# A change to a kernel

A Trainium2 kernel in raw Bass. Each change is traced through the code before it is run; then its result is given, and at the end why.

## The kernel

This version passes the check below.

~~~python
from contextlib import ExitStack
import concourse.bass as bass
from concourse import mybir
P = 128
QUAD = 32
WHOLE = 10
PE_TAKES = {"whole": 1.4, "group": 0.45, "fill": 1.1, "tiles": 0.33, "layer1": 2.6, "layer2": 1.75, "layer3": 0.45}
HANDS_TAKE = {"whole": 2.3, "group": 0.5, "fill": 0.35, "tiles": 0.55, "layer1": 0.6, "layer2": 0.4, "layer3": 0.3}
PACKING = 2.3
HAND_OVER = 0.25
GATHER, FIRST_LANDING = 1.038, 4.9
FIRST_TABLE, PREPARED = 7.75, 13.6
def plan_steps(ahead, n_whole, groups, n_chunks, n_fills):
    streams = [
        [("group", n) for n in range(len(groups))],
        [("fill", (c, f)) for c in range(n_chunks) for f in range(n_fills)],
        [(step, c) for c in range(n_chunks) for step in ("tiles", "layer1", "layer2", "layer3")],
        [("whole", (k, h)) for k in range(n_whole) for h in range(2)],
    ]
    gathers = [sum(end - first for _, first, end in groups[:n + 1]) for n in range(len(groups))]
    never = float("inf")
    now, hands = 0.0, PREPARED
    done = {}
    prepared = {(k, h): FIRST_TABLE + (PREPARED - FIRST_TABLE) * k / (ahead - 1) for k in range(ahead) for h in range(2)}
    plan, banks, half_done = [], [], False
    def ready(step, x):
        if step == "group":
            return never if half_done else FIRST_LANDING + GATHER * gathers[x]
        if step == "whole":
            return prepared[x]
        bank_free = done[banks[-2]] if step in ("fill", "tiles") and len(banks) > 1 else 0.0
        if step == "fill":
            needed = [("group", n) for n, (c, _, _) in enumerate(groups) if c == x[0]]
            if x[0] > 0:
                needed.append(("whole", (n_whole - 1, 1)))
        elif step == "tiles":
            needed = [("fill", (x, n_fills - 1))] + [("layer1", x - 1)] * (x > 0)
        else:
            needed = [({"layer1": "tiles", "layer2": "layer1", "layer3": "layer2"}[step], x)]
        return max([bank_free] + [done.get(s, never) for s in needed])
    while any(streams):
        best = min((stream for stream in streams if stream), key=lambda stream: max(now, ready(*stream[0])))
        step, x = best.pop(0)
        now = max(now, ready(step, x)) + PE_TAKES[step]
        if step == "whole":
            half_done = x[1] == 0
            done[step, x] = now + HAND_OVER + HANDS_TAKE["group"]
            if x[0] + ahead < n_whole:
                hands += HANDS_TAKE[step]
                prepared[x[0] + ahead, x[1]] = hands + HAND_OVER
        else:
            free = now if step == "group" else max(now, hands)
            done[step, x] = free + HANDS_TAKE[step] + 2 * HAND_OVER
            if step != "group":
                hands = free + HANDS_TAKE[step] + HAND_OVER
            if step == "fill" and x[1] == n_fills - 1:
                hands += PACKING
                done["fill", x] += PACKING
        if step in ("fill", "tiles"):
            banks.append((step, x))
        plan.append((step, x, round(now, 1)))
    return [(step, x) for step, x, _ in plan], plan
def slot_order(row_counts):
    small = sorted(range(len(row_counts)), key=lambda f: (row_counts[f], f))[:WHOLE]
    return sorted(small) + [f for f in range(len(row_counts)) if f not in small]
def pair_places(n_slots, at):
    places = []
    for j in range(1, n_slots, 2):
        places.append((j, at, j + 1))
        at += 2 * (j + 1)
    return places, at
def dlrm_tower_kernel(nc, dense, ids, ids_whole, tables, w1, b1, w2, b2, w3, out):
    F32, F32R, I32 = mybir.dt.float32, mybir.dt.float32r, mybir.dt.int32
    ALU, ACT = mybir.AluOpType, mybir.ActivationFunctionType
    NF = len(tables)
    NG = NF - WHOLE
    B, NDENSE = dense.shape
    H1, H2 = w2.shape
    CHUNKS = B // P
    T1, T2 = H1 // P, H2 // P
    SQ = P // QUAD
    NQ = P // SQ
    TG = 4
    GROUPS = [(c, first, min(first + TG, NF)) for c in range(CHUNKS)
              for first in range(WHOLE if c else 0, NF, TG)]
    B1 = B - P
    ROWBUFS = 2
    TABLEBUFS = 3
    PARTBUFS = 3
    AHEAD = PARTBUFS - 1
    FILLG = 8
    FILLS = NQ // FILLG
    TROWS = tables[0].shape[0]
    BLOCKS = -(-TROWS // P)
    TP = TROWS // BLOCKS
    assert all(t.shape[0] == TROWS for t in tables[:WHOLE]) and TP * BLOCKS == TROWS
    PLACES, NPACKED = pair_places(NF, NDENSE)
    KT = -(-NPACKED // P)
    KSIZE = [min(P, NPACKED - k * P) for k in range(KT)]
    HALF = T1 // 2
    assert HALF == T2 == 2 and NF <= QUAD and NF % 2 == 1
    ACT_BLOCKS = 2
    DVE_BLOCKS = BLOCKS - ACT_BLOCKS
    HALVES = [list(range(h * DVE_BLOCKS // 2, (h + 1) * DVE_BLOCKS // 2)) + [DVE_BLOCKS + h] for h in range(2)]
    assert ACT_BLOCKS == 2 and DVE_BLOCKS % 2 == 0
    plan = plan_steps(AHEAD, WHOLE, GROUPS, CHUNKS, FILLS)[0]
    turns = [(step, x[0] if step == "whole" else x) for step, x in plan
             if step == "group" or step == "whole" and x[1] == 1]
    def groups_of(c):
        return [n for n in range(len(GROUPS)) if GROUPS[n][0] == c]
    turn_at = {t: n for n, t in enumerate(turns)}
    fills = [(step, x) for step, x in plan if step in ("fill", "tiles")]
    fill_at = {t: n for n, t in enumerate(fills)}
    with ExitStack() as ctx:
        def sb(name, shape, dt=F32):
            return ctx.enter_context(nc.sbuf_tensor(name, shape, dt))
        def psum(name, shape):
            return ctx.enter_context(nc.psum_tensor(name, shape, F32))
        def sem(name):
            return ctx.enter_context(nc.semaphore(name))
        ids_sb = sb("ids_sb", [P, NF + (CHUNKS - 1) * NG], I32)
        ident = sb("ident", [P, P])
        rows = sb("rows", [P, ROWBUFS, NF, P])
        rows_t = sb("rows_t", [P, CHUNKS, P, QUAD])
        ids_wide = sb("ids_wide", [TP, TABLEBUFS, B1], I32)
        row_no = sb("row_no", [TP, BLOCKS])
        minus_row_no = sb("minus_row_no", [TP, BLOCKS])
        distance = sb("distance", [TP, ACT_BLOCKS, B1])
        table_sb = sb("table_sb", [TP, TABLEBUFS, BLOCKS * P])
        table_hi = sb("table_hi", [TP, PARTBUFS, BLOCKS * P], F32R)
        table_lo = sb("table_lo", [TP, PARTBUFS, BLOCKS * P], F32R)
        onehot = sb("onehot", [TP, PARTBUFS, BLOCKS, B1], F32R)
        prods = sb("prods", [P, NF, NQ])
        packed = sb("packed", [P, CHUNKS, NPACKED])
        packed_t = sb("packed_t", [P, KT, P])
        w1_sb = sb("w1_sb", [P, KT, H1])
        w2_sb = sb("w2_sb", [P, T1, H2])
        w3_sb = sb("w3_sb", [P, T2])
        b1_sb = sb("b1_sb", [P, T1])
        b2_sb = sb("b2_sb", [P, T2])
        h1_sb = sb("h1_sb", [P, T1, P])
        h2_sb = sb("h2_sb", [P, T2, P])
        y_sb = sb("y_sb", [1, B])
        turned_ps = [psum(f"turned_ps{i}", [P, TG, P]) for i in range(2)]
        ids_ps = [psum(f"ids_ps{i}", [P, B]) for i in range(2)]
        SPLIT_J = 1 + B // QUAD
        DVE_PLACES = [x for x in PLACES if x[0] < SPLIT_J]
        ACT_PLACES = [x for x in PLACES if x[0] >= SPLIT_J]
        prod_ps = [psum(f"prod_ps{i}", [P, 4, P]) for i in range(2)]
        mlp_ps = [psum("mlp_ps_dve", [P, 4, P]), psum("mlp_ps_act", [P, 4, P])]
        def flip_ps(c, i):
            return mlp_ps[i][:].rearrange("p a b -> p (a b)") if c == 0 else ids_ps[i][:]
        def mlp_bank(c, i):
            return turned_ps[i] if c == CHUNKS - 1 else mlp_ps[i]
        def h1_ps(c, t):
            return mlp_bank(c, t // HALF)[:, t % HALF, :]
        def h2_ps(c, u):
            return mlp_bank(c, u)[:, HALF, :]
        def y_ps(c):
            return mlp_bank(c, 0)[0:1, HALF + 1, :]
        ids_in = sem("ids_in")
        ids_wide_in = [sem(f"ids_wide_in{k}") for k in range(WHOLE)]
        table_in = [sem(f"table_in{k}") for k in range(WHOLE)]
        layer_in = sem("layer_in")
        ident_zero = sem("ident_zero")
        ident_ready = sem("ident_ready")
        row_no_ready = sem("row_no_ready")
        minus_row_no_ready = sem("minus_row_no_ready")
        pads_ready = sem("pads_ready")
        gathered = [sem(f"gathered_c{c}_s{first}") for c, first, _ in GROUPS]
        ids_placed = sem("ids_placed")
        hi_made = sem("hi_made")
        lo_made = sem("lo_made")
        distance_made = sem("distance_made")
        dve_onehot = sem("dve_onehot")
        act_onehot = sem("act_onehot")
        onehot_used = sem("onehot_used")
        turned = sem("turned")
        turn_copied = sem("turn_copied")
        filled = sem("filled")
        dve_fill = sem("dve_fill")
        act_fill = sem("act_fill")
        flipped = sem("flipped")
        dve_packed = sem("dve_packed")
        act_packed = sem("act_packed")
        tiles_copied = sem("tiles_copied")
        layer1 = sem("layer1")
        dve_h1 = sem("dve_h1")
        act_h1 = sem("act_h1")
        layer2 = sem("layer2")
        dve_h2 = sem("dve_h2")
        act_h2 = sem("act_h2")
        layer3 = sem("layer3")
        y_copied = sem("y_copied")
        y_out = sem("y_out")
        LAYER_IN = 16 * 6
        def wait(eng, semaphore, value):
            if value > 0:
                eng.wait_ge(semaphore, value)
        def bank(step, x):
            return prod_ps[fill_at[step, x] % 2]
        def fill_bank(x):
            return bank("fill", x)[:].rearrange("p a b -> p (a b)")[:, 0:FILLG * QUAD].rearrange(
                "p (m j) -> p m j", j=QUAD)
        def bank_free(eng, step, x):
            n = fill_at[step, x] - 2
            if n >= 0:
                before, y = fills[n]
                if before == "tiles":
                    eng.wait_ge(tiles_copied, y + 1)
                else:
                    eng.wait_ge((dve_fill, act_fill)[y[1] % 2], FILLS // 2 * y[0] + y[1] // 2 + 1)
        block = ctx.enter_context(nc.Block())
        @block.sync
        def _(sp):
            sp.dma_start(ids_sb[:], ids).then_inc(ids_in, 16)
            for k in range(WHOLE):
                if k >= TABLEBUFS:
                    sp.wait_ge(lo_made, k - TABLEBUFS + 1)
                    sp.wait_ge(ids_placed, k - TABLEBUFS + 1)
                    sp.wait_ge(distance_made, ACT_BLOCKS * (k - TABLEBUFS + 1))
                sp.dma_start(ids_wide[:, k % TABLEBUFS, :],
                             ids_whole[k:k + 1, :].to_broadcast([TP, B1])).then_inc(ids_wide_in[k], 16)
                sp.dma_start(table_sb[:, k % TABLEBUFS, :],
                             tables[k].rearrange("(p b) d -> p (b d)", b=BLOCKS)).then_inc(table_in[k], 16)
                if k == 4:
                    sp.dma_start(w1_sb[:], w1.rearrange("(k p) n -> p k n", p=P)).then_inc(layer_in, 16)
                    sp.dma_start(w2_sb[:], w2.rearrange("(t p) n -> p t n", p=P)).then_inc(layer_in, 16)
                    sp.dma_start(w3_sb[:], w3).then_inc(layer_in, 16)
                    sp.dma_start(b1_sb[:], b1).then_inc(layer_in, 16)
                    sp.dma_start(b2_sb[:], b2).then_inc(layer_in, 16)
                    sp.dma_start(packed[:, :, 0:NDENSE],
                                 dense.rearrange("(c p) k -> p c k", p=P)).then_inc(layer_in, 16)
            sp.wait_ge(y_copied, CHUNKS)
            sp.dma_start(out.rearrange("(a b) o -> a (b o)", a=1), y_sb[:]).then_inc(y_out, 16)
            sp.wait_ge(y_out, 16)
        @block.gpsimd
        def _(pool):
            nc.gpsimd.iota(row_no[:], pattern=[[1, BLOCKS]], base=0, channel_multiplier=BLOCKS,
                           allow_small_or_imprecise_dtypes=True).then_inc(row_no_ready, 1)
            nc.gpsimd.memset(ident[:], 0.0).then_inc(ident_zero, 1)
            pool.wait_ge(ident_zero, 1)
            nc.gpsimd.affine_select(out=ident[:], in_=ident[:], compare_op=ALU.not_equal, fill=1.0, base=0,
                                    pattern=[[-1, P]], channel_multiplier=1).then_inc(ident_ready, 1)
            pool.wait_ge(ids_in, 16)
            column = 0
            for n, (c, first, end) in enumerate(GROUPS):
                if c >= ROWBUFS:
                    pool.wait_ge(turned, 1 + max(m for m, (c1, first1, _) in enumerate(GROUPS)
                                                 if c1 == c - ROWBUFS and first1 < end))
                for slot in range(first, end):
                    nc.gpsimd.indirect_dma_start(
                        out=rows[:, c % ROWBUFS, slot, :], out_offset=None, in_=tables[slot][:, :],
                        in_offset=bass.IndirectOffsetOnAxis(ap=ids_sb[:, column:column + 1], axis=0)
                    ).then_inc(gathered[n], 16)
                    column += 1
        @block.tensor
        def _(pe):
            def turn_bank(n):
                if n >= 2:
                    pe.wait_ge(turn_copied, n - 1)
                return turned_ps[n % 2]
            def whole(x):
                k, h = x
                ps = turn_bank(turn_at["whole", k])
                pe.wait_ge(hi_made, k + 1)
                pe.wait_ge(lo_made, k + 1)
                for b in HALVES[h]:
                    if b < DVE_BLOCKS:
                        pe.wait_ge(dve_onehot, DVE_BLOCKS * k + b + 1)
                    else:
                        pe.wait_ge(act_onehot, ACT_BLOCKS * k + b - DVE_BLOCKS + 1)
                    for part in (table_hi, table_lo):
                        last = nc.tensor.matmul(
                            ps[:].rearrange("d a b -> d (a b)")[:, 0:B1],
                            part[:, k % PARTBUFS, b * P:(b + 1) * P], onehot[:, k % PARTBUFS, b, :],
                            start=(b == HALVES[0][0] and part is table_hi),
                            stop=(b == HALVES[1][-1] and part is table_lo))
                    last.then_inc(onehot_used, 1)
            def group(n):
                c, first, end = GROUPS[n]
                ps = turn_bank(turn_at["group", n])
                pe.wait_ge(gathered[n], 16 * (end - first))
                for slot in range(first, end):
                    last = nc.tensor.transpose(ps[:, slot - first, :], rows[:, c % ROWBUFS, slot, :], ident[:])
                last.then_inc(turned, 1)
            def fill(x):
                c, f = x
                if f == 0:
                    needed = [turn_at["group", n] for n in groups_of(c)]
                    if c > 0:
                        needed.append(turn_at["whole", WHOLE - 1])
                    pe.wait_ge(turn_copied, 1 + max(needed))
                bank_free(pe, "fill", x)
                for k in range(FILLG):
                    m = FILLG * f + k
                    for s in range(SQ):
                        sample = rows_t[:, c, SQ * m + s, :]
                        last = nc.tensor.matmul(fill_bank(x)[QUAD * s:QUAD * (s + 1), k, :], sample, sample,
                                                start=True, stop=True)
                last.then_inc(filled, 1)
            def tiles(c):
                bank_free(pe, "tiles", c)
                pe.wait_ge(dve_packed, c + 1)
                pe.wait_ge(act_packed, c + 1)
                if c == 0:
                    pe.wait_ge(layer_in, LAYER_IN)
                for k in range(KT):
                    last = nc.tensor.transpose(bank("tiles", c)[0:KSIZE[k], k, :],
                                               packed[:, c, k * P:k * P + KSIZE[k]], ident[:])
                last.then_inc(filled, 1)
            def layer1_(c):
                if c < CHUNKS - 1:
                    wait(pe, act_h2, c)
                    wait(pe, y_copied, c)
                else:
                    pe.wait_ge(turn_copied, len(turns))
                pe.wait_ge(tiles_copied, c + 1)
                for t in range(T1):
                    for k in range(KT):
                        last = nc.tensor.matmul(h1_ps(c, t), w1_sb[0:KSIZE[k], k, t * P:(t + 1) * P],
                                                packed_t[0:KSIZE[k], k, :], start=(k == 0), stop=(k == KT - 1))
                    if t % HALF == HALF - 1:
                        last.then_inc(layer1, 1)
            def layer2_(c):
                pe.wait_ge(dve_h1, c + 1)
                pe.wait_ge(act_h1, c + 1)
                for u in range(T2):
                    for t in range(T1):
                        last = nc.tensor.matmul(h2_ps(c, u), w2_sb[:, t, u * P:(u + 1) * P], h1_sb[:, t, :],
                                                start=(t == 0), stop=(t == T1 - 1))
                    last.then_inc(layer2, 1)
            def layer3_(c):
                pe.wait_ge(dve_h2, c + 1)
                pe.wait_ge(act_h2, c + 1)
                for u in range(T2):
                    last = nc.tensor.matmul(y_ps(c), w3_sb[:, u:u + 1], h2_sb[:, u, :],
                                            start=(u == 0), stop=(u == T2 - 1))
                last.then_inc(layer3, 1)
            pe.wait_ge(ident_ready, 1)
            pe.wait_ge(pads_ready, 1)
            steps = {"whole": whole, "group": group, "fill": fill, "tiles": tiles,
                     "layer1": layer1_, "layer2": layer2_, "layer3": layer3_}
            for step, x in plan:
                steps[step](x)
        def copy_fill(copy, x):
            samples = slice(x[1] * FILLG, (x[1] + 1) * FILLG)
            return copy(prods[:, 1:NF, samples].rearrange("p j m -> p m j"), fill_bank(x)[:, :, 1:NF])
        def copy_pairs(copy, c, i, j, at, width):
            first = QUAD * (j - (1, SPLIT_J)[i])
            return copy(packed[:, c, at:at + 2 * width].rearrange("p (a i) -> p a i", a=2),
                        flip_ps(c, i)[:, first:first + 2 * QUAD].rearrange("p (j i) -> p j i", i=QUAD)[:, :, 0:width])
        @block.vector
        def _(dve):
            def fill(x):
                c, f = x
                if f == 0:
                    wait(dve, flipped, 2 * c)
                if f % 2 == 0:
                    dve.wait_ge(filled, fill_at["fill", x] + 1)
                    copy_fill(nc.vector.tensor_copy, x).then_inc(dve_fill, 1)
                if f == FILLS - 1:
                    pack(c)
            def flip(c, i, first, end):
                at = QUAD * (first - (1, SPLIT_J)[i])
                nc.vector.transpose(flip_ps(c, i)[:, at:at + QUAD * (end - first)],
                                    prods[:, first:end, :].rearrange("p j m -> p (j m)")).then_inc(flipped, 1)
            def pack(c):
                dve.wait_ge(dve_fill, FILLS // 2 * (c + 1))
                dve.wait_ge(act_fill, FILLS // 2 * (c + 1))
                if c == 1:
                    dve.wait_ge(dve_onehot, DVE_BLOCKS * WHOLE)
                elif c > 1:
                    dve.wait_ge(act_packed, c)
                    dve.wait_ge(dve_packed, c)
                flip(c, 1, SPLIT_J, NF)
                flip(c, 0, 1, SPLIT_J)
                dve.wait_ge(flipped, 2 * c + 2)
                for place in DVE_PLACES:
                    last = copy_pairs(nc.vector.tensor_copy, c, 0, *place)
                last.then_inc(dve_packed, 1)
            def layer1_(c):
                wait(dve, layer2, 2 * c)
                dve.wait_ge(layer1, 2 * c + 1)
                for t in range(HALF):
                    last = nc.vector.tensor_scalar(h1_sb[:, t, :], h1_ps(c, t), b1_sb[:, t:t + 1], 0.0,
                                                   ALU.add, ALU.max)
                last.then_inc(dve_h1, 1)
            def layer2_(c):
                wait(dve, layer3, c)
                dve.wait_ge(layer2, T2 * c + 1)
                nc.vector.tensor_scalar(h2_sb[:, 0, :], h2_ps(c, 0), b2_sb[:, 0:1], 0.0,
                                        ALU.add, ALU.max).then_inc(dve_h2, 1)
            def layer3_(c):
                dve.wait_ge(layer3, c + 1)
                nc.vector.tensor_copy(y_sb[:, c * P:(c + 1) * P], y_ps(c)).then_inc(y_copied, 1)
            nc.vector.memset(rows_t[:, :, :, NF:QUAD].rearrange("d c b f -> d (c b) f"), 0.0).then_inc(pads_ready, 1)
            dve.wait_ge(row_no_ready, 1)
            def rest(k):
                dve.wait_ge(hi_made, k + 1)
                dve.wait_ge(table_in[k], 16)
                wait(dve, onehot_used, BLOCKS * (k - PARTBUFS + 1))
                nc.vector.tensor_tensor(table_lo[:, k % PARTBUFS, :], table_sb[:, k % TABLEBUFS, :],
                                        table_hi[:, k % PARTBUFS, :].bitcast(F32), ALU.subtract).then_inc(lo_made, 1)
            def onehots(k, h):
                dve.wait_ge(ids_placed, k + 1)
                for b in HALVES[h][:-1]:
                    nc.vector.tensor_scalar(onehot[:, k % PARTBUFS, b, :], ids_ps[k % 2][0:TP, 0:B1], row_no[:, b:b + 1],
                                            None, ALU.is_equal).then_inc(dve_onehot, 1)
            def whole(x):
                k, h = x[0] + AHEAD, x[1]
                if k < WHOLE:
                    if h == 0:
                        rest(k)
                    onehots(k, h)
            onehots(0, 0)
            rest(0)
            onehots(0, 1)
            for k in range(1, AHEAD):
                rest(k)
                onehots(k, 0)
                onehots(k, 1)
            steps = {"whole": whole, "fill": fill,
                     "layer1": layer1_, "layer2": layer2_, "layer3": layer3_}
            for step, x in plan:
                if (step, x) == ("fill", (0, 0)):
                    dve.wait_ge(layer_in, LAYER_IN)
                if step in steps:
                    steps[step](x)
        @block.scalar
        def _(act):
            def whole(x):
                k, h = x
                if k + AHEAD < WHOLE:
                    if h == 0:
                        split(k + AHEAD)
                    onehots(k + AHEAD, h)
                if h == 1:
                    act.wait_ge(onehot_used, BLOCKS * (k + 1))
                    nc.scalar.copy(rows_t[:, 1:, :, k].rearrange("d c b -> d (c b)"),
                                   turned_ps[turn_at["whole", k] % 2][:].rearrange("d a b -> d (a b)")[:, 0:B1]
                                   ).then_inc(turn_copied, 1)
            def group(n):
                c, first, end = GROUPS[n]
                act.wait_ge(turned, n + 1)
                nc.scalar.copy(rows_t[:, c, :, first:end],
                               turned_ps[turn_at["group", n] % 2][:, 0:end - first, :].rearrange("d f b -> d b f")
                               ).then_inc(turn_copied, 1)
            def split(k):
                act.wait_ge(ids_wide_in[k], 16)
                wait(act, dve_onehot, DVE_BLOCKS * (k - 1))
                nc.scalar.copy(ids_ps[k % 2][0:TP, 0:B1], ids_wide[:, k % TABLEBUFS, :]).then_inc(ids_placed, 1)
                act.wait_ge(table_in[k], 16)
                wait(act, onehot_used, BLOCKS * (k - PARTBUFS + 1))
                nc.scalar.copy(table_hi[:, k % PARTBUFS, :], table_sb[:, k % TABLEBUFS, :]).then_inc(hi_made, 1)
            def onehots(k, h):
                if h == 0:
                    wait(act, act_onehot, ACT_BLOCKS * k)
                    for i in range(ACT_BLOCKS):
                        b = DVE_BLOCKS + i
                        nc.scalar.activation(distance[:, i, :], ids_wide[:, k % TABLEBUFS, :], ACT.Abs,
                                             bias=minus_row_no[:, b:b + 1]).then_inc(distance_made, 1)
                act.wait_ge(distance_made, ACT_BLOCKS * k + h + 1)
                nc.scalar.activation(onehot[:, k % PARTBUFS, DVE_BLOCKS + h, :], distance[:, h, :], ACT.Relu,
                                     bias=1.0, scale=-1.0).then_inc(act_onehot, 1)
            def fill(x):
                c, f = x
                if f == 0:
                    wait(act, flipped, 2 * c)
                if f % 2 == 1:
                    act.wait_ge(filled, fill_at["fill", x] + 1)
                    copy_fill(nc.scalar.copy, x).then_inc(act_fill, 1)
                if f == FILLS - 1:
                    act.wait_ge(flipped, 2 * c + 1)
                    for place in ACT_PLACES:
                        last = copy_pairs(nc.scalar.copy, c, 1, *place)
                    last.then_inc(act_packed, 1)
            def tiles(c):
                wait(act, layer1, 2 * c)
                act.wait_ge(filled, fill_at["tiles", c] + 1)
                for k in range(KT):
                    last = nc.scalar.copy(packed_t[0:KSIZE[k], k, :], bank("tiles", c)[0:KSIZE[k], k, :])
                last.then_inc(tiles_copied, 1)
            def layer1_(c):
                wait(act, layer2, 2 * c)
                act.wait_ge(layer1, 2 * c + 2)
                for t in range(HALF, T1):
                    last = nc.scalar.activation(h1_sb[:, t, :], h1_ps(c, t), ACT.Relu, bias=b1_sb[:, t:t + 1])
                last.then_inc(act_h1, 1)
            def layer2_(c):
                wait(act, layer3, c)
                act.wait_ge(layer2, T2 * c + 2)
                nc.scalar.activation(h2_sb[:, 1, :], h2_ps(c, 1), ACT.Relu, bias=b2_sb[:, 1:2]).then_inc(act_h2, 1)
            act.wait_ge(row_no_ready, 1)
            nc.scalar.activation(minus_row_no[:], row_no[:], ACT.Identity, scale=-1.0).then_inc(minus_row_no_ready, 1)
            act.wait_ge(minus_row_no_ready, 1)
            for k in range(AHEAD):
                split(k)
                onehots(k, 0)
                onehots(k, 1)
            steps = {"whole": whole, "group": group, "fill": fill, "tiles": tiles, "layer1": layer1_, "layer2": layer2_}
            for n, (step, x) in enumerate(plan):
                if step == "fill" and x == (0, 0):
                    act.wait_ge(layer_in, LAYER_IN)
                if step in steps:
                    steps[step](x)
def kernel(**inputs):
    import numpy as np
    import concourse.bacc as bacc
    from concourse.bass_utils import run_bass_kernel_spmd
    a = {k: np.asarray(v) for k, v in inputs.items()}
    B, NF = a["ids"].shape
    order = slot_order([a[f"tbl_{f}"].shape[0] for f in range(NF)])
    ids = a["ids"][:, order].reshape(B // P, P // QUAD, QUAD, NF).transpose(0, 2, 1, 3).reshape(B // P, P, NF)
    n_dense = a["dense_ctx"].shape[1]
    places, n_packed = pair_places(NF, n_dense)
    n_rows = a["W_top1"].shape[0]
    w1 = np.zeros((-(-n_packed // P) * P, a["W_top1"].shape[1]), a["W_top1"].dtype)
    for first, at, width in places:
        for j in (first, first + 1):
            for i in range(j):
                lo, hi = sorted((order[i], order[j]))
                w1[at + (j - first) * width + i] = a["W_top1"][hi * (hi - 1) // 2 + lo]
    w1[:n_dense] = a["W_top1"][n_rows - n_dense:]
    arrays = {
        "dense": a["dense_ctx"],
        "ids": np.ascontiguousarray(np.concatenate([ids[0]] + [ids[c][:, WHOLE:] for c in range(1, B // P)], axis=1)),
        "ids_whole": np.ascontiguousarray(ids[1:, :, :WHOLE].transpose(2, 0, 1).reshape(WHOLE, B - P)),
        "w1": w1, "w2": a["W_top2"],
        "w3": np.ascontiguousarray(a["W_top3"].reshape(-1, P).T),
        "b1": np.ascontiguousarray(a["b_top1"].reshape(-1, P).T),
        "b2": np.ascontiguousarray(a["b_top2"].reshape(-1, P).T),
        **{f"tbl_{f}": a[f"tbl_{f}"] for f in range(NF)},
    }
    nc = bacc.Bacc("TRN2", target_bir_lowering=False, num_devices=1)
    ap = {k: nc.dram_tensor(f"in_{k}", v.shape, mybir.dt.from_np(v.dtype), kind="ExternalInput").ap()
          for k, v in arrays.items()}
    out = nc.dram_tensor("out_y", (B, 1), mybir.dt.float32, kind="ExternalOutput").ap()
    dlrm_tower_kernel(nc, ap["dense"], ap["ids"], ap["ids_whole"], [ap[f"tbl_{f}"] for f in order],
                      ap["w1"], ap["b1"], ap["w2"], ap["b2"], ap["w3"], out)
    r = run_bass_kernel_spmd(nc, [{f"in_{k}": v for k, v in arrays.items()}], core_ids=[0])
    return r.results[0]["out_y"]
~~~

## The check

Each version is built for the chip and then run in the instruction-level simulator with its race detector on. The run must end, and the outputs must be finite and agree with the reference within bounds. A version can fail by a data race, a semaphore race, a deadlock, NaN or inf, wrong values, a read of memory that it has not written, or a refusal by the build. The simulator fills memory that was never written with NaN and refuses most reads of bytes that still belong to an earlier tile. The race detector takes semaphore waits and drains, with what follows from them, as order. Queue order serves between TensorE's matmuls and transposes, except in the row-tile case below; on another engine it does not order a compute instruction's write after an earlier compute instruction's read, whatever the distance. It also counts as data races, when nothing orders them, two engines on one PSUM bank and 32-partition quadrant, reads included; two matmuls from different row tiles of one tiling mode into one bank and quadrant; and two Pool instructions in which different Q7 cores both read or both write the same 16 partitions, the cores being counted from each operand's start partition. A wait on an engine's compute instruction covers its earlier compute instructions. Most reads of SBUF or PSUM bytes last written under another tensor's name are refused, padding included.

## Change 1, to the kernel above

~~~diff
--- before.py
+++ after.py
@@ -8,6 +8,7 @@
 HANDS_TAKE = {"whole": 2.3, "group": 0.5, "fill": 0.35, "tiles": 0.55, "layer1": 0.6, "layer2": 0.4, "layer3": 0.3}
 PACKING = 2.3
 HAND_OVER = 0.25
+FINAL_MARGIN = 1.5
 GATHER, FIRST_LANDING = 1.038, 4.9
 FIRST_TABLE, PREPARED = 7.75, 13.6
 def plan_steps(ahead, n_whole, groups, n_chunks, n_fills):
@@ -38,8 +39,15 @@
         else:
             needed = [({"layer1": "tiles", "layer2": "layer1", "layer3": "layer2"}[step], x)]
         return max([bank_free] + [done.get(s, never) for s in needed])
+    final = FIRST_LANDING + GATHER * gathers[-1] + FINAL_MARGIN
+    def start(stream):
+        step, x = stream[0]
+        at = max(now, ready(step, x))
+        if step in ("layer1", "layer2") and x < n_chunks - 1 and streams[1] and at + PE_TAKES[step] > final:
+            return never
+        return at
     while any(streams):
-        best = min((stream for stream in streams if stream), key=lambda stream: max(now, ready(*stream[0])))
+        best = min((stream for stream in streams if stream), key=start)
         step, x = best.pop(0)
         now = max(now, ready(step, x)) + PE_TAKES[step]
         if step == "whole":
@@ -143,7 +151,7 @@
         y_sb = sb("y_sb", [1, B])
         turned_ps = [psum(f"turned_ps{i}", [P, TG, P]) for i in range(2)]
         ids_ps = [psum(f"ids_ps{i}", [P, B]) for i in range(2)]
-        SPLIT_J = 1 + B // QUAD
+        SPLIT_J = 13
         DVE_PLACES = [x for x in PLACES if x[0] < SPLIT_J]
         ACT_PLACES = [x for x in PLACES if x[0] >= SPLIT_J]
         prod_ps = [psum(f"prod_ps{i}", [P, 4, P]) for i in range(2)]
@@ -323,13 +331,16 @@
                     if t % HALF == HALF - 1:
                         last.then_inc(layer1, 1)
             def layer2_(c):
-                pe.wait_ge(dve_h1, c + 1)
-                pe.wait_ge(act_h1, c + 1)
-                for u in range(T2):
-                    for t in range(T1):
+                for t in range(T1):
+                    if t < HALF:
+                        pe.wait_ge(dve_h1, HALF * c + t + 1)
+                    else:
+                        pe.wait_ge(act_h1, HALF * c + t - HALF + 1)
+                    for u in range(T2):
                         last = nc.tensor.matmul(h2_ps(c, u), w2_sb[:, t, u * P:(u + 1) * P], h1_sb[:, t, :],
                                                 start=(t == 0), stop=(t == T1 - 1))
-                    last.then_inc(layer2, 1)
+                        if t == T1 - 1:
+                            last.then_inc(layer2, 1)
             def layer3_(c):
                 pe.wait_ge(dve_h2, c + 1)
                 pe.wait_ge(act_h2, c + 1)
@@ -383,9 +394,8 @@
                 wait(dve, layer2, 2 * c)
                 dve.wait_ge(layer1, 2 * c + 1)
                 for t in range(HALF):
-                    last = nc.vector.tensor_scalar(h1_sb[:, t, :], h1_ps(c, t), b1_sb[:, t:t + 1], 0.0,
-                                                   ALU.add, ALU.max)
-                last.then_inc(dve_h1, 1)
+                    nc.vector.tensor_scalar(h1_sb[:, t, :], h1_ps(c, t), b1_sb[:, t:t + 1], 0.0,
+                                            ALU.add, ALU.max).then_inc(dve_h1, 1)
             def layer2_(c):
                 wait(dve, layer3, c)
                 dve.wait_ge(layer2, T2 * c + 1)
@@ -485,8 +495,8 @@
                 wait(act, layer2, 2 * c)
                 act.wait_ge(layer1, 2 * c + 2)
                 for t in range(HALF, T1):
-                    last = nc.scalar.activation(h1_sb[:, t, :], h1_ps(c, t), ACT.Relu, bias=b1_sb[:, t:t + 1])
-                last.then_inc(act_h1, 1)
+                    nc.scalar.activation(h1_sb[:, t, :], h1_ps(c, t), ACT.Relu,
+                                         bias=b1_sb[:, t:t + 1]).then_inc(act_h1, 1)
             def layer2_(c):
                 wait(act, layer3, c)
                 act.wait_ge(layer2, T2 * c + 2)
~~~

### Trace

1. The diff, hunk by hunk.
   - `FINAL_MARGIN = 1.5`: a planning constant.
   - `plan_steps`: a `start` key that makes `layer1`/`layer2` of a chunk before the last unattractive while fills remain, if the step would end after `final`. It alters the order of the plan that PE, DVE and ACT share.
   - `SPLIT_J = 13` in place of `1 + B // QUAD`: touches `flip_ps` columns, `DVE_PLACES`, `ACT_PLACES`.
   - PE `layer2_`: `t` becomes the outer loop. Waits become per tile on `dve_h1` and `act_h1`. Touches `h2_ps` banks and `layer2`.
   - DVE `layer1_`: one `dve_h1` increment per tile.
   - ACT `layer1_`: one `act_h1` increment per tile.

2. The planner. Can `start` choose a step whose dependency is not yet planned, giving a deadlock? It returns `never` only for streams[2] heads `layer1`/`layer2`, and only while `streams[1]` holds fills. Fills need `group` steps and, for c > 0, `("whole", (n_whole - 1, 1))`; neither needs a layer step. A group is `never` only when `half_done`, and then the second half of the whole table has a finite time. The bank term uses `done[banks[-2]]`, which is set once the step is planned. Some finite candidate therefore exists until the fills are exhausted, and after that `start` stops returning `never` for layers. Closed.

3. Deferring layers in the plan. `tiles` of chunk x still follows `layer1` of x-1 in its own stream, so `wait(act, layer1, 2 * c)` names increments planned earlier. The last chunk's `pe.wait_ge(turn_copied, len(turns))` comes after the last fill, which comes after every turn. `bank_free` indexes the actual `fills` list, so it follows any order. Chunk 0 flips into `mlp_ps`, chunks above it into `ids_ps`. So fills of chunks 1 and later running before `layer1` of chunk 0 do not write the banks that `layer1` of chunk 0 will fill. `packed` has a slice per chunk. `prods` is guarded by `wait(dve, flipped, 2 * c)` and its ACT twin. Closed.

4. `SPLIT_J = 13`. It is odd, so the pairs (1,2) to (11,12) go to DVE and (13,14) onward to ACT; no pair straddles. DVE flips use 32 * (13 - 1) = 384 columns. ACT flips use 32 * (NF - 13) columns. The second fits a 512-column bank if NF is at most 29; the printed lines fix only that NF is odd and at most 32. For 27 slots it is 14 * 32 = 448. `flip`, `copy_pairs` and the place lists all use the same name, so they agree. With NF = 31 it would be 576 columns, but the value of NF is not printed; this stays a small doubt.

5. Semaphore counts for h1. HALF = 2, T1 = 4. DVE increments `dve_h1` twice per chunk: 1, 2 for chunk 0, 3, 4 for chunk 1. PE waits `HALF * c + t + 1`: for c = 0, 1 and 2; for c = 1, 3 and 4. ACT increments `act_h1` twice, and PE waits `HALF * c + t - HALF + 1`: t = 2 gives 1, t = 3 gives 2 for c = 0. For a last chunk c = 3 both reach 7 and 8. Each semaphore has one incrementing engine. No other line waits on them. The counts match.

6. `layer2` increments. At t = 3 PE issues u = 0 with an increment, then u = 1 with an increment: two per chunk. DVE waits `T2 * c + 1`, ACT `T2 * c + 2`, so each waits for its own u. A wait on PE's later instruction covers earlier ones. Closed.

7. Accumulation groups. Two groups, u = 0 and u = 1, are now open together. `h2_ps(c, u)` is `mlp_bank(c, u)[:, HALF, :]`, so u = 0 lies in bank 0 and u = 1 in bank 1. The Trainium skill's PSUM page says a `first_mm` clears bits over its whole bank and written quadrants, not data. Different banks do not disturb each other, and the h1 data keep their bytes. The sums are sound.

8. Who else is in those banks when PE starts `layer2_`? For c = 0, `h1_ps(0, 0)` and `h1_ps(0, 1)` are tiles 0 and 1 of `mlp_ps[0]`; `h1_ps(0, 2)` and `h1_ps(0, 3)` are tiles 0 and 1 of `mlp_ps[1]`. h2 goes to tile 2 of each. All span 128 partitions, hence every quadrant.
   - Trip t = 0: PE passes `pe.wait_ge(dve_h1, 1)` after DVE's first `tensor_scalar`. DVE then runs its second, reading `h1_ps(0, 1)` in bank 0. PE writes `h2_ps(0, 0)` in bank 0. Does anything order them? The second DVE increment, value 2, is waited for only at t = 1, after this write. Nothing does.
   - Still t = 0, u = 1: PE writes `h2_ps(0, 1)` in bank 1. No `act_h1` wait has been issued; the first stands at t = 2. ACT's two activations read `h1_ps(0, 2)` and `h1_ps(0, 3)` in that bank. Their start depends only on `layer1` reaching 2, and PE does not wait for them.

9. Could another wait close it? The DVE side waits `dve.wait_ge(layer1, 2 * c + 1)`, which orders PE's earlier matmuls before the reads, not the reads before later matmuls. ACT's wait does likewise. The removed pair `dve_h1 >= c + 1` and `act_h1 >= c + 1`, with one increment on the last tile, had been what kept both banks empty of readers before the first h2 write. The PSUM page states that any two engines on one bank and quadrant collide even at different columns. The last chunk has the same pattern in `turned_ps`.

10. Weighing. The planner, counts and accumulation flags hold; the NF width doubt is conditional. The unordered PE write against DVE and ACT reads in one bank exists on every chunk and every schedule, with h2 columns distinct from h1 columns but bank and quadrants shared. The values could well come out right in simulation, yet the race detector counts such a pair. The forecast is a data race of the PSUM bank kind, met at the first `layer2` step.

Verdict before the run: it fails with a data race (chance of passing: 4 in 100).

### Result

The version failed with a data race.

~~~text
PsumBankConflict: PSUM bank conflict (core 0): PE WRITE(mlp_ps_dve) and the earlier DVE READ(mlp_ps_dve) both use PSUM bank 6, partitions 0-31, and nothing orders them: the earlier instruction is DVE instruction #93 and engine PE is only synchronized with DVE instructions through #92.
Prior Instruction I-1611 : DVE TensorScalarPtr out=[dt.float32@h1_sb_set+128:[[512, 128], [1, 128]]] in=[dt.float32@mlp_ps_dve_set+128:[[512, 128], [1, 128]], dt.float32@b1_sb_set+1:[[4, 128], [1, 1]], 0] op0=AluOpType.add reverse0=False op1=AluOpType.max reverse1=False apply_transpose=False is_tensor_scalar_addr=False is_scalar_tensor_tensor=False is_tensor_tensor_scan=False negate_second_output=False  update:S[dve_h1]++1
Current Instruction I-1034 :  PE Matmult wait:S[dve_h1]>=1 out=[dt.float32@mlp_ps_dve_set+256:[[512, 128], [1, 128]]] in=[dt.float32@h1_sb_set:[[512, 128], [1, 128]], dt.float32@w2_sb_set:[[1024, 128], [1, 128]]] start_tensor_calc=True stop_tensor_calc=False tile_size=(128, 128) tile_position=(0, 0) 
~~~

## Trying a fix

Step 8 found it: DVE #93 still reads tile 1 of `mlp_ps_dve` (bank 6) while PE, synchronized through #92 by `dve_h1` >= 1, writes tile 2. The last chunk's h2 needs `mlp_ps`, idle by then; earlier chunks lack spare banks and need both readers finished.

~~~diff
--- before.py
+++ after.py
@@ -164,5 +164,5 @@
             return mlp_bank(c, t // HALF)[:, t % HALF, :]
         def h2_ps(c, u):
-            return mlp_bank(c, u)[:, HALF, :]
+            return mlp_ps[u][:, HALF, :]
         def y_ps(c):
             return mlp_bank(c, 0)[0:1, HALF + 1, :]
@@ -332,4 +332,7 @@
                         last.then_inc(layer1, 1)
             def layer2_(c):
+                if c < CHUNKS - 1:
+                    pe.wait_ge(dve_h1, HALF * (c + 1))
+                    pe.wait_ge(act_h1, HALF * (c + 1))
                 for t in range(T1):
                     if t < HALF:
~~~

Earlier chunks write h2 only after both h1 readers finish. The last chunk keeps its per-tile waits, with h1 in `turned_ps` and h2 in `mlp_ps`. Its first `dve_h1` wait covers DVE's earlier y copy, and `layer3_` of the preceding chunk already waited for `act_h2`. The counts are reachable and no PSUM is added. The remaining risk is a hidden fault in the new plan order or in `SPLIT_J`; a pass is likely. Chance of passing: 88 in 100.

The patched version passed the check.

The run confirms the bank fault gone in the simulator; the patched version was not run on a chip. It cures the fault, but chunks before the last give up their per-tile overlap. The cause's "need both readers finished" is too strong: u = 0 needs only DVE's reads finished, if u = 1 is delayed. "The last chunk's h2 needs `mlp_ps`" is likewise a choice: such an order could stay in `turned_ps`. No hunk was tested alone.

## Why change 1 failed

The rule stands in the check's text and on the Trainium skill's PSUM page: two engines on one bank and quadrant need order, whatever the columns. Before the change, one increment on each engine's last h1 tile, awaited ahead of every h2 matmul, protected these lines. By that page, accesses that overlap on a chip raise `PSUM_COLLISION`, and colliding reads mostly return wrong data.

The trace in hindsight. The forecast was right, and steps 8 and 9 decided it. Step 8's second conflict, ACT's reads against the u = 1 write, is not in the message, but the code shows it; the patched version removes it with the early `act_h1` wait, or in the last chunk with the separate bank. Step 4's doubt over NF = 31 did not come true in this test, since the patched version passes with `SPLIT_J = 13`. Step 5's last chunk c = 3 is an assumption, as B is not printed.

To carry over. When one wait on a whole stage is split into per-tile waits, check that the early consumer's output does not share a PSUM bank and quadrant with tiles another engine may still be reading or writing, even at other columns.
